# A change to a kernel

A Trainium2 kernel in Tile for eight cores. Each change is traced through the code before it is run; then its result is given, and at the end why.

## The inputs

From the reference program:

~~~python
kernel_name = 'mk_audio_tower_d1_tok_audfeat512_r4_853c15'
~~~

The reference program's inputs, by name, type and shape, before any split over the cores:

~~~text
x: bfloat16 [8, 64, 1000]
L0_tok_W1: bfloat16 [202, 808]
L0_tok_b1: bfloat16 [808]
L0_tok_W2: bfloat16 [808, 128]
L0_tok_b2: bfloat16 [128]
L0_attn_A: bfloat16 [32, 32]
L0_attn_B: bfloat16 [32, 128]
L0_attn_C: bfloat16 [128, 32]
L0_attn_D: bfloat16 [128]
L0_attn_log_dt: bfloat16 [128]
L0_attn_W_out: bfloat16 [128, 128]
L0_attn_b_out: bfloat16 [128]
L0_ffn_Wuz: bfloat16 [256, 128]
L0_ffn_buz: bfloat16 [256]
L0_ffn_Wwz: bfloat16 [256, 256]
L0_ffn_bwz: bfloat16 [256]
L0_ffn_Wur: bfloat16 [256, 128]
L0_ffn_bur: bfloat16 [256]
L0_ffn_Wwr: bfloat16 [256, 256]
L0_ffn_bwr: bfloat16 [256]
L0_ffn_Wu: bfloat16 [256, 128]
L0_ffn_bu: bfloat16 [256]
L0_ffn_Ww: bfloat16 [256, 256]
L0_ffn_bw: bfloat16 [256]
L0_ffn_Wo: bfloat16 [128, 256]
L0_ffn_bo: bfloat16 [128]
~~~

## The kernel

This version passes the check below.

~~~python
import numpy as np
import ml_dtypes
import concourse.bass as bass
import concourse.tile as tile
from concourse import mybir
DT = mybir.dt
AF = mybir.ActivationFunctionType
OP = mybir.AluOpType
ET = mybir.EngineType
F32, F16, BF = DT.float32, DT.float16, DT.bfloat16
L = 320
CHUNKS = [(0, 16), (16, 32), (32, 64), (64, 128), (128, 192), (192, 256), (256, 320)]
NDBL = 19
PI = float(np.pi)
def input_shard_spec():
    return {"x": (("core_a", "core_b", "hbm"), None, None)}
def _dft_table():
    n = np.arange(200)[:, None].astype(np.float64)
    k = np.arange(101)[None, :].astype(np.float64)
    ph = 2 * np.pi * ((n * k) % 200) / 200
    c, s = np.cos(ph), -np.sin(ph)
    s[:, 0] = 0.0
    s[:, 100] = 0.0
    out = np.zeros((128, 2, 2, 2, 101), ml_dtypes.bfloat16)
    for i, m in enumerate((c, s)):
        hi = m.astype(ml_dtypes.bfloat16)
        lo = (m - hi.astype(np.float64)).astype(ml_dtypes.bfloat16)
        for j, w in enumerate((hi, lo)):
            out[:, 0, j, i] = w[:128]
            out[:72, 1, j, i] = w[128:]
    ident = np.eye(128, dtype=ml_dtypes.bfloat16)
    return np.concatenate([ident, out.reshape(128, -1)], axis=1)
def kernel(tc, ins, outs):
    nc = tc.nc
    from contextlib import ExitStack
    with ExitStack() as es:
        sb = es.enter_context(tc.sbuf_pool(name="sb", bufs=1))
        def T(shape, dt, name):
            return sb.tile(shape, dt, name=name)
        mm = nc.tensor.matmul
        V, A_, G = nc.vector, nc.scalar, nc.gpsimd
        table = nc.inline_tensor(_dft_table(), name="dfttab")
        tab = T([128, 128 + 808], BF, "tab")
        x_sb = T([128, 3, 256], BF, "x_sb")
        xr = ins["x"][:, :, :].flatten().rearrange("(t p) -> t p", p=200)
        ld = T([128, 128], BF, "ld")
        a_bf = T([32, 32], BF, "a_bf")
        b_bf = T([32, 128], BF, "b_bf")
        c_bf = T([128, 32], BF, "c_bf")
        d_bf = T([128, 1], BF, "d_bf")
        w1a = T([102, 808], BF, "w1a")
        w1b = T([101, 808], BF, "w1b")
        w2 = T([101, 8, 128], BF, "w2")
        b2bc = T([128, 128], BF, "b2bc")
        bobc = T([128, 128], BF, "bobc")
        wout = T([128, 128], BF, "wout")
        wn = {k: T([128, 2, 256], BF, "wn" + k) for k in "rzc"}
        un = {k: T([128, 2, 128], BF, "un" + k) for k in "rzc"}
        won = T([128, 256], BF, "won")
        biasL = T([128, 3, 256], BF, "biasL")
        boP = T([128, 128], BF, "boP")
        ab16, an16 = T([102, L], F16, "ab16"), T([101, L], F16, "an16")
        ones = T([128, 128], BF, "ones")
        nhalf = T([128, 1], F32, "nhalf")
        tiny = T([128, 1], F32, "tiny")
        G.memset(nhalf[:], -0.5)
        G.memset(tiny[:], 1e-30)
        G.memset(x_sb[:, :, 200:256], 0.0)
        G.memset(x_sb[64:128, 2, 0:200], 0.0)
        G.memset(ab16[96:102, :], 1.0 / 32)
        G.memset(boP[:], 0.0)
        G.memset(biasL[:], 0.0)
        G.memset(ones[:], 1.0)
        suf = {"r": "r", "z": "z", "c": ""}
        sp, ac = nc.sync, nc.scalar
        sp.dma_start(out=ld[:], in_=ins["L0_attn_log_dt"][:].partition_broadcast(128))
        ac.dma_start(out=tab[:], in_=table[:, :])
        sp.dma_start(out=x_sb[:, 0, 0:200], in_=xr[0:128, :])
        sp.dma_start(out=a_bf[:], in_=ins["L0_attn_A"][:, :])
        sp.dma_start(out=x_sb[:, 1, 0:200], in_=xr[128:256, :])
        sp.dma_start(out=x_sb[:64, 2, 0:200], in_=xr[256:320, :])
        ac.dma_start(out=w1b[:], in_=ins["L0_tok_W1"][101:202, :])
        sp.dma_start(out=w1a[0:101, :], in_=ins["L0_tok_W1"][0:101, :])
        sp.dma_start(out=w1a[101:102, :], in_=ins["L0_tok_b1"][:].unsqueeze(0))
        sp.dma_start(out=w2[:], in_=ins["L0_tok_W2"][:, :].rearrange("(c p) d -> p c d", p=101))
        sp.dma_start(out=b2bc[:], in_=ins["L0_tok_b2"][:].partition_broadcast(128))
        sp.dma_start(out=b_bf[:], in_=ins["L0_attn_B"][:, :])
        sp.dma_start(out=wout[:], in_=ins["L0_attn_W_out"][:, :])
        sp.dma_start(out=c_bf[:], in_=ins["L0_attn_C"][:, :])
        sp.dma_start(out=d_bf[:], in_=ins["L0_attn_D"][:].unsqueeze(1))
        sp.dma_start(out=bobc[:], in_=ins["L0_attn_b_out"][:].partition_broadcast(128))
        for k in "rzc":
            sp.dma_start(out=wn[k][:], in_=ins["L0_ffn_Ww" + suf[k]][:, :].rearrange("(h p) d -> p h d", p=128))
            sp.dma_start(out=un[k][:], in_=ins["L0_ffn_Wu" + suf[k]][:, :].rearrange("(h p) d -> p h d", p=128))
        for i, k in enumerate("rzc"):
            sp.dma_start(out=biasL[0:1, i, :], in_=ins["L0_ffn_bu" + suf[k]][:].unsqueeze(0))
            sp.dma_start(out=biasL[1:2, i, :], in_=ins["L0_ffn_bw" + suf[k]][:].unsqueeze(0))
        sp.dma_start(out=won[:], in_=ins["L0_ffn_Wo"][:, :])
        sp.dma_start(out=boP[0:1, :], in_=ins["L0_ffn_bo"][:].unsqueeze(0))
        idb = tab[:, 0:128]
        dft = tab[:, 128:].rearrange("p (k j i f) -> p k j i f", k=2, j=2, i=2)
        id16 = T([128, 128], F16, "id16")
        id32 = T([32, 32], F32, "id32")
        I2 = T([32, 32], F32, "I2")
        pro = ExitStack()
        pp = pro.enter_context(tc.psum_pool(name="pp", bufs=1))
        pR, pP, pX, pRE, pIM, pH0, pH1, pW = [pp.tile([128, 512], F32, name="q" + n) for n in ("R", "P", "X", "RE", "IM", "H0", "H1", "W")]
        e = T([128, 128], F32, "e")
        A_.activation(e[:], ld[:], AF.Exp)
        V.tensor_copy(id32[:], tab[:32, 0:32])
        V.tensor_scalar(I2[:], id32[:], 2.0, None, op0=OP.mult)
        V.tensor_scalar(e[:], e[:], 1e-4, 1.0, op0=OP.max, op1=OP.min)
        dts = T([128, 1], F32, "dts")
        V.reduce_sum(dts[:], e[:], axis=mybir.AxisListType.X)
        mh = T([128, 2], F32, "mh")
        V.tensor_scalar(mh[:, 0:1], dts[:], -0.5 / 128, None, op0=OP.mult)
        V.tensor_scalar(mh[:, 1:2], dts[:], 1.0 / 128, None, op0=OP.mult)
        M = T([32, 32], F32, "M")
        V.scalar_tensor_tensor(M[:], a_bf[:], mh[:32, 0:1], id32[:], op0=OP.mult, op1=OP.add)
        Msq = T([32, 32], F32, "Msq")
        V.tensor_tensor(Msq[:], M[:], M[:], op=OP.mult)
        ss = T([32, 1], F32, "ss")
        V.reduce_sum(ss[:], Msq[:], axis=mybir.AxisListType.X)
        Dr = T([32, 1], F32, "Dr")
        G.tensor_tensor(Dr[:], ss[:], nhalf[:32, :], op=OP.pow)
        Mq = T([32, 32], F32, "Mq")
        V.tensor_scalar(Mq[:], M[:], Dr[:, 0:1], None, op0=OP.mult)
        MqT = T([32, 32], F32, "MqT")
        V.transpose(MqT[:], Mq[:])
        Rm = [T([32, 32], F32, f"Rm{i}") for i in range(3)]
        Pm = [T([32, 32], F32, f"Pm{i}") for i in range(2)]
        qR, qP = pR[:32, 0:32], pP[:32, 0:32]
        mm(qR, MqT[:], MqT[:], start=True, stop=True)
        V.scalar_tensor_tensor(Rm[0][:], qR, -1.0 / 32, id32[:], op0=OP.mult, op1=OP.add)
        V.tensor_tensor(Pm[0][:], Rm[0][:], id32[:], op=OP.add)
        for k in range(NDBL):
            a, b = k % 3, (k + 1) % 3
            mm(qR, Rm[a][:], Rm[a][:], start=True, stop=True)
            V.tensor_copy(Rm[b][:], qR)
            mm(qP, Rm[b][:], Pm[k % 2][:], start=True, stop=True)
            V.tensor_tensor(Pm[1 - k % 2][:], qP, Pm[k % 2][:], op=OP.add)
        P = Pm[NDBL % 2]
        Xm = T([32, 32], F32, "Xm")
        XT = T([32, 32], F32, "XT")
        Zm = T([32, 32], F32, "Zm")
        mm(qR, Mq[:], P[:], start=True, stop=True)
        mm(qP, P[:], Mq[:], start=True, stop=True)
        V.tensor_scalar(Xm[:], qR, 1.0 / 32, None, op0=OP.mult)
        V.tensor_scalar(XT[:], qP, 1.0 / 32, None, op0=OP.mult)
        mm(qR, MqT[:], Xm[:], start=True, stop=True)
        V.tensor_tensor(Zm[:], I2[:], qR, op=OP.subtract)
        mm(qP, Zm[:], XT[:], start=True, stop=True)
        invT = T([32, 32], F32, "invT")
        V.tensor_scalar(invT[:], qP, Dr[:, 0:1], None, op0=OP.mult)
        AbT = T([128, 128], F16, "AbT")
        BbT = T([128, 128], F16, "BbT")
        G.memset(AbT[:], 0.0)
        G.memset(BbT[:], 0.0)
        b32 = T([32, 128], F32, "b32")
        G.tensor_copy(b32[:], b_bf[:])
        pB = pR[:, 64:96]
        mm(pB, b32[:], invT[:], start=True, stop=True)
        V.tensor_scalar(BbT[:, 0:32], pB, mh[:, 1:2], None, op0=OP.mult)
        V.scalar_tensor_tensor(AbT[:32, 0:32], invT[:], 2.0, id32[:], op0=OP.mult, op1=OP.subtract)
        xT = T([128, 2, 384], BF, "xT")
        xb = pX[:, :].bitcast(BF)
        x16 = pX[:, :].bitcast(F16)
        g16 = T([101, 8, L], F16, "g16")
        h = T([128, 3, 128], F32, "h")
        hb2 = T([128, 3, 128], F32, "hb2")
        x1 = T([128, 3, 128], F16, "x1")
        x1T = T([128, 384], F16, "x1T")
        nj = (128, 128, 64)
        def layernorm(dst, src, nm, eng=None):
            n = src.shape[0]
            p0 = src.base_partition() if callable(src.base_partition) else src.base_partition
            st = T([128, 6], F32, "st" + nm)
            ag = T([128, 2], F32, "ag" + nm)
            rs = T([128, 1], F32, "rs" + nm)
            ve = T([128, 1], F32, "ve" + nm)
            sl = slice(p0, p0 + n)
            ops = [
                lambda: V.bn_stats(st[sl, :], src),
                lambda: V.bn_aggr(ag[sl, :], st[sl, :]),
                lambda: V.tensor_scalar(ve[sl, :], ag[sl, 1:2], 1e-5, None, op0=OP.add),
                lambda: G.tensor_tensor(rs[sl, :], ve[sl, :], nhalf[sl, :], op=OP.pow),
                lambda: (eng or V).tensor_scalar(dst, src, ag[sl, 0:1], rs[sl, 0:1], op0=OP.subtract, op1=OP.mult),
            ]
            return ops
        slices = ((0, 128, (0,)), (128, L, (1, 2)))
        f = {}
        for q, (a, b, js) in enumerate(slices):
            for n in ("re2", "im2", "xa", "sx", "sy", "s", "r", "den", "rec", "w", "at", "iq", "m", "q0"):
                f[n, q] = T([101, b - a], F32, f"{n}_{q}")
        def front(q):
            a, b, js = slices[q]
            o = 0 if q == 0 else 256
            n = 128 * len(js)
            for kh in range(2):
                for i, j in enumerate(js):
                    nc.tensor.transpose(xb[:, o + kh * n + i * 128:o + kh * n + i * 128 + 128], x_sb[:, j, kh * 128:kh * 128 + 128], idb)
            A_.activation(xT[:, :, a:a + n], xb[:, o:o + 2 * n].rearrange("p (k c) -> p k c", k=2), AF.Copy)
            RE, IM = pRE[:101, a:b], pIM[:101, a:b]
            for i, dst in enumerate((RE, IM)):
                c = 0
                for kh in range(2):
                    for j in range(2):
                        mm(dst, dft[:, kh, j, i, :], xT[:, kh, a:b], start=(c == 0), stop=(c == 3))
                        c += 1
            A_.activation(f["re2", q][:], RE, AF.Square)
            A_.activation(f["im2", q][:], IM, AF.Square)
            G.tensor_tensor(f["s", q][:], f["re2", q][:], f["im2", q][:], op=OP.add)
            A_.activation(f["xa", q][:], RE, AF.Abs)
        def mid(q):
            a, b, js = slices[q]
            RE, IM = pRE[:101, a:b], pIM[:101, a:b]
            A_.activation(f["r", q][:], f["s", q][:], AF.Sqrt)
            V.scalar_tensor_tensor(f["den", q][:], f["r", q][:], 1e-30, f["xa", q][:], op0=OP.max, op1=OP.add)
            V.reciprocal(f["rec", q][:], f["den", q][:])
            A_.activation(ab16[0:101, a:b], f["r", q][:], AF.Copy, scale=1.0 / 32)
            A_.activation(f["sx", q][:], RE, AF.Sign, bias=tiny[:101, 0:1])
            A_.activation(f["sy", q][:], IM, AF.Sign, bias=tiny[:101, 0:1])
            V.tensor_tensor(f["iq", q][:], IM, f["sx", q][:], op=OP.mult)
            G.tensor_tensor(f["m", q][:], f["sy", q][:], f["sx", q][:], op=OP.mult)
            G.tensor_tensor(f["q0", q][:], f["sy", q][:], f["m", q][:], op=OP.subtract)
            V.tensor_tensor(f["w", q][:], f["iq", q][:], f["rec", q][:], op=OP.mult)
        def back(q):
            a, b, js = slices[q]
            A_.activation(f["at", q][:], f["w", q][:], AF.Arctan)
            V.scalar_tensor_tensor(an16[:, a:b], f["q0", q][:], PI / 4, f["at", q][:], op0=OP.mult, op1=OP.add)
            for m in range(8):
                pm = (pH0, pH1)[m % 2][:101, 0:b - a]
                mm(pm, w1a[:, m * 101:(m + 1) * 101], ab16[:, a:b], start=True, stop=False)
                mm(pm, w1b[:, m * 101:(m + 1) * 101], an16[:, a:b], start=False, stop=True)
                er = T([101, b - a], F32, f"er{q}{m}")
                A_.activation(er[:], pm, AF.Erf, scale=float(32 / np.sqrt(2)))
                V.scalar_tensor_tensor(g16[:, m, a:b], er[:], 1.0, pm, op0=OP.add, op1=OP.mult)
            for j in js:
                n = nj[j]
                ph = (pRE, pIM, pH0)[j][:n, 384:512] if j < 2 else pH0[:n, 0:128]
                for m in range(8):
                    mm(ph, g16[:, m, j * 128:j * 128 + n], w2[:, m, :], start=(m == 0), stop=(m == 7))
                V.scalar_tensor_tensor(h[:n, j, :], ph, 16.0, b2bc[:n, :], op0=OP.mult, op1=OP.add)
                for g in layernorm(x1[:n, j, :], h[:n, j, :], f"a{j}"):
                    g()
                G.tensor_tensor(hb2[:n, j, :], h[:n, j, :], bobc[:n, :], op=OP.add)
                nc.tensor.transpose(x16[:, j * 128:j * 128 + n], x1[:n, j, :], id16[:n, :n])
                A_.activation(x1T[:, j * 128:j * 128 + n], x16[:, j * 128:j * 128 + n], AF.Copy)
        front(0)
        V.tensor_scalar(w1b[:], w1b[:], 1.0 / 16, None, op0=OP.mult)
        front(1)
        mid(0)
        mid(1)
        G.tensor_copy(id16[:], idb)
        back(0)
        back(1)
        W = {}
        wb = pW[:, :].bitcast(BF)
        for k in "rzc":
            W[k] = T([128, 2, 256], BF, "W" + k)
            for ih in range(2):
                for oh in range(2):
                    nc.tensor.transpose(wb[:, ih * 256 + oh * 128:ih * 256 + oh * 128 + 128], wn[k][:, oh, ih * 128:(ih + 1) * 128], idb)
            A_.activation(W[k][:].rearrange("p a b -> p (a b)"), wb[:, 0:512], AF.Copy)
        UW = T([128, 3, 256], BF, "UW")
        for i, k in enumerate("rzc"):
            for oh in range(2):
                nc.tensor.transpose(wb[:, i * 256 + oh * 128:i * 256 + oh * 128 + 128], un[k][:, oh, :], idb)
        A_.activation(UW[:].rearrange("p a b -> p (a b)"), wb[:, 0:768], AF.Copy)
        WoT = T([128, 2, 128], BF, "WoT")
        wtT = T([128, 128], BF, "wtT")
        for kh in range(2):
            nc.tensor.transpose(wb[:, kh * 128:kh * 128 + 128], won[:, kh * 128:(kh + 1) * 128], idb)
        nc.tensor.transpose(wb[:, 256:384], wout[:], idb)
        A_.activation(WoT[:].rearrange("p a b -> p (a b)"), wb[:, 0:256], AF.Copy)
        A_.activation(wtT[:], wb[:, 256:384], AF.Copy)
        WDT = T([128, 128], F16, "WDT")
        d32 = T([128, 1], F32, "d32")
        V.tensor_copy(d32[:], d_bf[:])
        V.tensor_scalar(WDT[:], wtT[:], d32[:, 0:1], None, op0=OP.mult)
        WCT = T([128, 128], F16, "WCT")
        G.memset(WCT[:], 0.0)
        mm(pW[:32, 256:384], c_bf[:], wtT[:], start=True, stop=True)
        V.tensor_copy(WCT[:32, :], pW[:32, 256:384])
        for j in range(3):
            n = nj[j]
            mm(pW[:n, 384:512], x1T[:, j * 128:j * 128 + n], WDT[:], start=True, stop=True)
            V.tensor_tensor(hb2[:n, j, :], pW[:n, 384:512], hb2[:n, j, :], op=OP.add)
        pro.close()
        ps = es.enter_context(tc.psum_pool(name="ps", bufs=1))
        RR = ps.tile([128, 2, 512], F32, name="RR")
        CC = ps.tile([128, 2, 512], F32, name="CC")
        ZZ = ps.tile([128, 2, 512], F32, name="ZZ")
        U = ps.tile([128, 512], F32, name="U")
        X = ps.tile([128, 512], F32, name="X")
        PB = {k: (b[:, 0, :], b[:, 1, :]) for k, b in (("r", RR), ("c", CC), ("z", ZZ))}
        mm(U[:, 0:L], BbT[:], x1T[:, 0:L], start=True, stop=True)
        S = T([128, 384], F16, "S")
        G.memset(S[:], 0.0)
        hist = T([128, L + 1, 4], F32, "hist")
        V.memset(hist[:, 0, :], 0.0)
        hv = lambda t: hist[:, t, :].rearrange("p (m i) -> p m i", i=2)[:, :, 1]
        hs16 = T([128, 2, 384], F16, "hs16")
        G.memset(hs16[:], 0.0)
        WS = T([128, 2, 256], F16, "WS")
        two = lambda n, dt: [T([128, 2], dt, n + str(i)) for i in range(2)]
        z, rh = two("z", F32), two("rh", F16)
        four = lambda n: [T([128, 2, 2], F32, n + str(i)) for i in range(2)]
        om, cv = four("om"), four("cv")
        for t in om:
            G.memset(t[:], 0.0)
        flat = lambda x: x[:].rearrange("p m i -> p (m i)")
        c16 = two("c16", F16)
        vp = [T([128, 2, 2], F16, f"vp{i}") for i in range(2)]
        h1 = T([128, 3, 128], F32, "h1")
        x2 = [T([128, 128], F16, f"x2_{i}") for i in range(2)]
        for t in x2:
            G.memset(t[:], 0.0)
        x2T = [T([128, 64], F16, f"x2T_{i}") for i in range(2)]
        o32 = T([128, 128], F32, "o32")
        mine = T([128, 3, 128], BF, "mine")
        G.memset(mine[:], 0.0)
        started = set()
        def wmm(bank, col, w, kh, m, rhs):
            mm(bank[m][:, col:col + 1], w[:, kh, m * 128:(m + 1) * 128], rhs, start=False, stop=True, skip_group_check=True)
        def ssm_mm(k):
            if 0 < k < L:
                mm(U[:, k:k + 1], AbT[:], S[:, k - 1:k], start=False, stop=True, skip_group_check=True)
        def ssm_act(k):
            if k < L:
                A_.activation(S[:, k:k + 1], U[:, k:k + 1], AF.Tanh)
        def bulk(ci, which):
            t0, t1 = CHUNKS[ci]
            for i, k in enumerate("rzc"):
                if k not in which:
                    continue
                for m in range(2):
                    bk = PB[k][m]
                    st = (k, m) not in started
                    started.add((k, m))
                    mm(bk[:, t0:t1], UW[:, i, m * 128:(m + 1) * 128], x2T[ci % 2][:, 0:t1 - t0], start=st, stop=False, skip_group_check=True)
                    mm(bk[:, t0:t1], biasL[:, i, m * 128:(m + 1) * 128], ones[:, 0:t1 - t0], start=False, stop=True, skip_group_check=True)
        def post(ci):
            t0, t1 = CHUNKS[ci]
            j = t0 // 128
            p1 = t1 - j * 128
            p0 = 0 if t1 <= 32 else t0 - j * 128
            sl = slice(p0, p1)
            hh = h1[sl, j, :]
            xx = x2[ci % 2]
            ln = layernorm(xx[sl, :], hh, f"b{ci}", G)
            off = t0 - j * 128
            def a_mm():
                mm(X[:, 0:128], S[:, j * 128:(j + 1) * 128], WCT[:], start=True, stop=True)
            def a_add():
                V.tensor_tensor(hh, X[sl, 0:128], hb2[sl, j, :], op=OP.add)
            def tr():
                mm(X[:, 0:t1 - t0], xx[:], id16[:, off:off + t1 - t0], start=True, stop=True)
            def cp():
                A_.activation(x2T[ci % 2][:, 0:t1 - t0], X[:, 0:t1 - t0], AF.Copy)
            return [
                [("pe", a_mm), ("dve", a_add)],
                [("dve", ln[0])],
                [("dve", ln[1])],
                [("dve", ln[2])],
                [("pool", ln[3]), ("pool", ln[4])],
                [("pe", tr)],
                [("act", cp), ("pe", lambda: bulk(ci, "r"))],
                [("pe0", lambda: bulk(ci, "c")), ("pe", lambda: bulk(ci, "z"))],
            ]
        def outp(t0, t1):
            j = t0 // 128
            sl = slice(t0 - j * 128, t1 - j * 128)
            def cv():
                A_.activation(hs16[:, :, t0:t1], hist[:, t0 + 1:t1 + 1, :].rearrange("p t (m i) -> p m t i", i=2)[:, :, :, 1], AF.Copy)
            def om_():
                for kh in range(2):
                    mm(X[:, 0:128], hs16[:, kh, j * 128:(j + 1) * 128], WoT[:, kh, :], start=(kh == 0), stop=False)
                mm(X[:, 0:128], ones[:], boP[:], start=False, stop=True)
            def sg():
                A_.activation(o32[sl, :], X[sl, 0:128], AF.Sigmoid)
            def ad():
                G.tensor_tensor(mine[sl, j, :], o32[sl, :], h1[sl, j, :], op=OP.add)
            return [[("act", cv)], [("pe", om_)], [("act", sg)], [("pool", ad)]]
        sched = {}
        def place(start, items):
            for i, it in enumerate(items):
                for slot, f in it:
                    sched.setdefault((start + i, slot), []).append(f)
        def run(t, slot):
            for f in sched.get((t, slot), []):
                f()
        with tc.manual_schedule(engines={ET.PE, ET.Activation, ET.DVE, ET.Pool}):
            nssm = CHUNKS[0][1]
            for k in range(nssm):
                ssm_mm(k)
                ssm_act(k)
            for it in post(0):
                for s in ("act", "pe", "pe0", "dve", "dve0", "pool"):
                    for slot, f in it:
                        if slot == s:
                            f()
            cur = nssm
            ci = 1
            tnow = 0
            for ci in range(1, len(CHUNKS)):
                done = (CHUNKS[ci][1] - nssm + 1) // 2
                place(done, post(ci))
            for t0 in range(0, 256, 64):
                place(t0 + 66 if t0 + 66 + 4 <= L else L, outp(t0, t0 + 64))
            for t in range(L):
                a, b = t % 2, 1 - t % 2
                RP = slice(408 + 2 * a, 410 + 2 * a)
                if t > 0:
                    for kh in range(2):
                        for m in range(2):
                            wmm(PB["r"], t, WS, kh, m, c16[b][:, kh:kh + 1])
                    ssm_act(cur)
                    cur += 1
                    for kh in range(2):
                        V.tensor_tensor(vp[b][:, kh, 1:2], om[b][:, kh, 1:2], c16[b][:, kh:kh + 1], op=OP.mult)
                    V.tensor_tensor_scan(hist[:, t, :], flat(om[b]), flat(cv[b]), 0.0, op0=OP.mult, op1=OP.add)
                    for kh, m in ((0, 1), (1, 0), (1, 1)):
                        wmm(PB["z"], t, W["z"], kh, m, vp[b][:, kh, 0:1])
                    ssm_mm(cur)
                    for kh in range(2):
                        for m in range(2):
                            wmm(PB["z"], t, W["z"], kh, m, vp[b][:, kh, 1:2])
                    A_.activation(RR[:, 0, RP], RR[:, :, t], AF.Sigmoid)
                    ssm_act(cur)
                    cur += 1
                    run(t, "dve0")
                    V.tensor_tensor(rh[a][:], RR[:, 0, RP], hv(t), op=OP.mult)
                A_.activation(om[a][:, 0, 1:2], ZZ[:, 0, t:t + 1], AF.Sigmoid, scale=-1.0)
                A_.activation(z[a][:], ZZ[:, :, t], AF.Sigmoid)
                A_.activation(om[a][:, 1, 1:2], ZZ[:, 1, t:t + 1], AF.Sigmoid, scale=-1.0)
                G.tensor_tensor(vp[a][:, :, 0], z[a][:], hv(t), op=OP.mult)
                G.tensor_tensor(cv[a][:, :, 1], z[a][:], hv(t), op=OP.mult)
                run(t, "pool")
                run(t, "pe0")
                ssm_mm(cur)
                if t > 0:
                    for m in range(2):
                        for kh in range(2):
                            wmm(PB["c"], t, W["c"], kh, m, rh[a][:, kh:kh + 1])
                if t < L - 1:
                    A_.activation(WS[:, 0, 192:256], W["r"][:, 0, 192:256], AF.Copy, scale=om[a][:, 0, 1:2])
                run(t, "act")
                for m in range(2):
                    A_.activation(c16[a][:, m:m + 1], PB["c"][m][:, t:t + 1], AF.Tanh)
                A_.activation(cv[a][:, :, 0], CC[:, :, t], AF.Tanh)
                run(t, "pe")
                if t < L - 1:
                    run(t, "dve")
                    V.tensor_scalar(WS[:, 0, 0:192], W["r"][:, 0, 0:192], om[a][:, 0, 1:2], None, op0=OP.mult)
                    V.tensor_scalar(WS[:, 1, :], W["r"][:, 1, :], om[a][:, 1, 1:2], None, op0=OP.mult)
                    for kh in range(2):
                        for m in range(2):
                            wmm(PB["r"], t + 1, W["r"], kh, m, vp[a][:, kh, 0:1])
                    wmm(PB["z"], t + 1, W["z"], 0, 0, vp[a][:, 0, 0:1])
                else:
                    run(t, "dve")
            a = (L - 1) % 2
            V.tensor_tensor_scan(hist[:, L, :], flat(om[a]), flat(cv[a]), 0.0, op0=OP.mult, op1=OP.add)
            for t in range(L, L + 8):
                for s in ("pe0", "act", "pe", "dve", "dve0", "pool"):
                    run(t, s)
            for it in outp(256, 320):
                for slot, f in it:
                    f()
        every = T([128, 8, 384], BF, "every")
        with tc.collective(replica_groups=[list(range(8))], shared_outs=[every[:]], sems=1) as cc:
            (recv,) = cc.sems
            cc.remote_dma_broadcast_einops(every[:], mine[:].rearrange("p a b -> p (a b)"), remote_sem=recv, repeat="R p f -> S p R f")
            cc.wait_inc(recv, 16, acquire=[every[:]])
        out = outs[0]
        ev = every[:].rearrange("p r (j d) -> p r j d", j=3)
        for j in range(2):
            (nc.sync if j else nc.scalar).dma_start(out=out[:, j * 128:(j + 1) * 128, :].rearrange("r p d -> p r d"), in_=ev[:, :, j, :])
        nc.sync.dma_start(out=out[:, 256:320, :].rearrange("r p d -> p r d"), in_=ev[:64, :, 2, :])
~~~

## The check

Each version is built for the chip and then run in the instruction-level simulator with its race detector on. The run must end, and the outputs must be finite and agree with the reference within bounds. A version can fail by a data race, a semaphore race, a deadlock, NaN or inf, wrong values, a read of memory that it has not written, or a refusal by the build. The simulator fills memory that was never written with NaN and refuses most reads of bytes that still belong to an earlier tile. Tile gives a tile its slot at its first write; tiles of one tag take their slots in the order in which the code first writes them, while other ready work may be reordered; a deadlock over slots is found when the kernel is built. The race detector takes semaphore waits and drains, with what follows from them, as order. Queue order serves between TensorE's matmuls and transposes, except in the row-tile case below; on another engine it does not order a compute instruction's write after an earlier compute instruction's read, whatever the distance. It also counts as data races, when nothing orders them, two engines on one PSUM bank and 32-partition quadrant, reads included; two matmuls from different row tiles of one tiling mode into one bank and quadrant; and two Pool instructions in which different Q7 cores both read or both write the same 16 partitions, the cores being counted from each operand's start partition. A wait on an engine's compute instruction covers its earlier compute instructions. Most reads of SBUF or PSUM bytes last written under another tensor's name are refused, padding included.

## Change 1, to the kernel above

~~~diff
--- before.py
+++ after.py
@@ -79,7 +79,7 @@
         sp.dma_start(out=a_bf[:], in_=ins["L0_attn_A"][:, :])
         sp.dma_start(out=x_sb[:, 1, 0:200], in_=xr[128:256, :])
         sp.dma_start(out=x_sb[:64, 2, 0:200], in_=xr[256:320, :])
-        ac.dma_start(out=w1b[:], in_=ins["L0_tok_W1"][101:202, :])
+        sp.dma_start(out=w1b[:], in_=ins["L0_tok_W1"][101:202, :])
         sp.dma_start(out=w1a[0:101, :], in_=ins["L0_tok_W1"][0:101, :])
         sp.dma_start(out=w1a[101:102, :], in_=ins["L0_tok_b1"][:].unsqueeze(0))
         sp.dma_start(out=w2[:], in_=ins["L0_tok_W2"][:, :].rearrange("(c p) d -> p c d", p=101))
@@ -102,69 +102,76 @@
         id16 = T([128, 128], F16, "id16")
         id32 = T([32, 32], F32, "id32")
         I2 = T([32, 32], F32, "I2")
+        pk = es.enter_context(tc.psum_pool(name="pk", bufs=1))
+        U = pk.tile([128, 512], F32, name="U")
+        X = pk.tile([128, 512], F32, name="X")
         pro = ExitStack()
         pp = pro.enter_context(tc.psum_pool(name="pp", bufs=1))
-        pR, pP, pX, pRE, pIM, pH0, pH1, pW = [pp.tile([128, 512], F32, name="q" + n) for n in ("R", "P", "X", "RE", "IM", "H0", "H1", "W")]
-        e = T([128, 128], F32, "e")
-        A_.activation(e[:], ld[:], AF.Exp)
-        V.tensor_copy(id32[:], tab[:32, 0:32])
-        V.tensor_scalar(I2[:], id32[:], 2.0, None, op0=OP.mult)
-        V.tensor_scalar(e[:], e[:], 1e-4, 1.0, op0=OP.max, op1=OP.min)
-        dts = T([128, 1], F32, "dts")
-        V.reduce_sum(dts[:], e[:], axis=mybir.AxisListType.X)
-        mh = T([128, 2], F32, "mh")
-        V.tensor_scalar(mh[:, 0:1], dts[:], -0.5 / 128, None, op0=OP.mult)
-        V.tensor_scalar(mh[:, 1:2], dts[:], 1.0 / 128, None, op0=OP.mult)
-        M = T([32, 32], F32, "M")
-        V.scalar_tensor_tensor(M[:], a_bf[:], mh[:32, 0:1], id32[:], op0=OP.mult, op1=OP.add)
-        Msq = T([32, 32], F32, "Msq")
-        V.tensor_tensor(Msq[:], M[:], M[:], op=OP.mult)
-        ss = T([32, 1], F32, "ss")
-        V.reduce_sum(ss[:], Msq[:], axis=mybir.AxisListType.X)
-        Dr = T([32, 1], F32, "Dr")
-        G.tensor_tensor(Dr[:], ss[:], nhalf[:32, :], op=OP.pow)
-        Mq = T([32, 32], F32, "Mq")
-        V.tensor_scalar(Mq[:], M[:], Dr[:, 0:1], None, op0=OP.mult)
-        MqT = T([32, 32], F32, "MqT")
-        V.transpose(MqT[:], Mq[:])
+        pR, pP, pRE, pIM, pH0, pH1 = [pp.tile([128, 512], F32, name="q" + n) for n in ("R", "P", "RE", "IM", "H0", "H1")]
+        plan = []
+        def at(t, *fns):
+            for fn in fns:
+                plan.append((t, len(plan), fn))
+        e, dts, mh = T([128, 128], F32, "e"), T([128, 1], F32, "dts"), T([128, 2], F32, "mh")
+        M, Msq, Mq, MqT, Xm, XT, Zm, invT = [T([32, 32], F32, n) for n in ("M", "Msq", "Mq", "MqT", "Xm", "XT", "Zm", "invT")]
+        ss, Dr = T([32, 1], F32, "ss"), T([32, 1], F32, "Dr")
         Rm = [T([32, 32], F32, f"Rm{i}") for i in range(3)]
         Pm = [T([32, 32], F32, f"Pm{i}") for i in range(2)]
+        AbT, BbT = T([128, 128], F16, "AbT"), T([128, 128], F16, "BbT")
+        b32 = T([32, 128], F32, "b32")
         qR, qP = pR[:32, 0:32], pP[:32, 0:32]
-        mm(qR, MqT[:], MqT[:], start=True, stop=True)
-        V.scalar_tensor_tensor(Rm[0][:], qR, -1.0 / 32, id32[:], op0=OP.mult, op1=OP.add)
-        V.tensor_tensor(Pm[0][:], Rm[0][:], id32[:], op=OP.add)
-        for k in range(NDBL):
-            a, b = k % 3, (k + 1) % 3
-            mm(qR, Rm[a][:], Rm[a][:], start=True, stop=True)
-            V.tensor_copy(Rm[b][:], qR)
-            mm(qP, Rm[b][:], Pm[k % 2][:], start=True, stop=True)
-            V.tensor_tensor(Pm[1 - k % 2][:], qP, Pm[k % 2][:], op=OP.add)
-        P = Pm[NDBL % 2]
-        Xm = T([32, 32], F32, "Xm")
-        XT = T([32, 32], F32, "XT")
-        Zm = T([32, 32], F32, "Zm")
-        mm(qR, Mq[:], P[:], start=True, stop=True)
-        mm(qP, P[:], Mq[:], start=True, stop=True)
-        V.tensor_scalar(Xm[:], qR, 1.0 / 32, None, op0=OP.mult)
-        V.tensor_scalar(XT[:], qP, 1.0 / 32, None, op0=OP.mult)
-        mm(qR, MqT[:], Xm[:], start=True, stop=True)
-        V.tensor_tensor(Zm[:], I2[:], qR, op=OP.subtract)
-        mm(qP, Zm[:], XT[:], start=True, stop=True)
-        invT = T([32, 32], F32, "invT")
-        V.tensor_scalar(invT[:], qP, Dr[:, 0:1], None, op0=OP.mult)
-        AbT = T([128, 128], F16, "AbT")
-        BbT = T([128, 128], F16, "BbT")
+        AX = mybir.AxisListType.X
         G.memset(AbT[:], 0.0)
         G.memset(BbT[:], 0.0)
-        b32 = T([32, 128], F32, "b32")
-        G.tensor_copy(b32[:], b_bf[:])
+        at(11.1, lambda: A_.activation(e[:], ld[:], AF.Exp),
+           lambda: V.tensor_copy(id32[:], tab[:32, 0:32]),
+           lambda: V.tensor_scalar(e[:], e[:], 1e-4, 1.0, op0=OP.max, op1=OP.min),
+           lambda: V.reduce_sum(dts[:], e[:], axis=AX),
+           lambda: V.tensor_scalar(mh[:, 0:1], dts[:], -0.5 / 128, None, op0=OP.mult),
+           lambda: V.scalar_tensor_tensor(M[:], a_bf[:], mh[:32, 0:1], id32[:], op0=OP.mult, op1=OP.add),
+           lambda: V.tensor_tensor(Msq[:], M[:], M[:], op=OP.mult),
+           lambda: V.reduce_sum(ss[:], Msq[:], axis=AX),
+           lambda: G.tensor_tensor(Dr[:], ss[:], nhalf[:32, :], op=OP.pow))
+        at(13.5, lambda: V.tensor_scalar(mh[:, 1:2], dts[:], 1.0 / 128, None, op0=OP.mult),
+           lambda: V.tensor_scalar(I2[:], id32[:], 2.0, None, op0=OP.mult))
+        at(14.1, lambda: V.tensor_scalar(Mq[:], M[:], Dr[:, 0:1], None, op0=OP.mult),
+           lambda: V.transpose(MqT[:], Mq[:]))
+        TA = 14.7
+        at(TA, lambda: mm(qR, MqT[:], MqT[:], start=True, stop=True),
+           lambda: V.scalar_tensor_tensor(Rm[0][:], qR, -1.0 / 32, id32[:], op0=OP.mult, op1=OP.add),
+           lambda: V.tensor_tensor(Pm[0][:], Rm[0][:], id32[:], op=OP.add))
+        DA = 0.604
+        def dbl(k):
+            a, b = k % 3, (k + 1) % 3
+            t = TA + DA * (k + 1)
+            at(t, lambda: mm(qR, Rm[a][:], Rm[a][:], start=True, stop=True))
+            if k > 0:
+                upd(k - 1, t + 0.01)
+            at(t + 0.29, lambda: V.tensor_copy(Rm[b][:], qR))
+        def upd(k, t):
+            b = (k + 1) % 3
+            at(t, lambda: mm(qP, Rm[b][:], Pm[k % 2][:], start=True, stop=True))
+            at(t + 0.3, lambda: V.tensor_tensor(Pm[1 - k % 2][:], qP, Pm[k % 2][:], op=OP.add))
+        for k in range(NDBL):
+            dbl(k)
+        TE = TA + DA * (NDBL + 1)
+        upd(NDBL - 1, TE)
+        P = Pm[NDBL % 2]
         pB = pR[:, 64:96]
-        mm(pB, b32[:], invT[:], start=True, stop=True)
-        V.tensor_scalar(BbT[:, 0:32], pB, mh[:, 1:2], None, op0=OP.mult)
-        V.scalar_tensor_tensor(AbT[:32, 0:32], invT[:], 2.0, id32[:], op0=OP.mult, op1=OP.subtract)
+        at(TE + 0.6, lambda: mm(qR, Mq[:], P[:], start=True, stop=True),
+           lambda: mm(qP, P[:], Mq[:], start=True, stop=True),
+           lambda: V.tensor_scalar(Xm[:], qR, 1.0 / 32, None, op0=OP.mult),
+           lambda: V.tensor_scalar(XT[:], qP, 1.0 / 32, None, op0=OP.mult))
+        at(TE + 1.2, lambda: mm(qR, MqT[:], Xm[:], start=True, stop=True),
+           lambda: V.tensor_tensor(Zm[:], I2[:], qR, op=OP.subtract))
+        at(TE + 1.8, lambda: mm(qP, Zm[:], XT[:], start=True, stop=True),
+           lambda: V.tensor_scalar(invT[:], qP, Dr[:, 0:1], None, op0=OP.mult))
+        at(TE + 2.4, lambda: mm(pB, b32[:], invT[:], start=True, stop=True),
+           lambda: V.scalar_tensor_tensor(AbT[:32, 0:32], invT[:], 2.0, id32[:], op0=OP.mult, op1=OP.subtract),
+           lambda: V.tensor_scalar(BbT[:, 0:32], pB, mh[:, 1:2], None, op0=OP.mult))
+        TS = TE + 3.1
         xT = T([128, 2, 384], BF, "xT")
-        xb = pX[:, :].bitcast(BF)
-        x16 = pX[:, :].bitcast(F16)
+        xb = X[:, :].bitcast(BF)
         g16 = T([101, 8, L], F16, "g16")
         h = T([128, 3, 128], F32, "h")
         hb2 = T([128, 3, 128], F32, "hb2")
@@ -192,111 +199,118 @@
         for q, (a, b, js) in enumerate(slices):
             for n in ("re2", "im2", "xa", "sx", "sy", "s", "r", "den", "rec", "w", "at", "iq", "m", "q0"):
                 f[n, q] = T([101, b - a], F32, f"{n}_{q}")
-        def front(q):
+        def dftmm(dst, i, a, b):
+            c = 0
+            for kh in range(2):
+                for j in range(2):
+                    mm(dst, dft[:, kh, j, i, :], xT[:, kh, a:b], start=(c == 0), stop=(c == 3))
+                    c += 1
+        def tok(q, tx, tc_, td, tq, ts, tr, txa, tsx, tsy, tden, tiq, trec, tw, tat, tan, tab_):
             a, b, js = slices[q]
-            o = 0 if q == 0 else 256
-            n = 128 * len(js)
+            o, n = (0, 128) if q == 0 else (256, 256)
+            RE, IM = pRE[:101, a:b], pIM[:101, a:b]
+            F = lambda nm: f[nm, q][:]
             for kh in range(2):
                 for i, j in enumerate(js):
-                    nc.tensor.transpose(xb[:, o + kh * n + i * 128:o + kh * n + i * 128 + 128], x_sb[:, j, kh * 128:kh * 128 + 128], idb)
-            A_.activation(xT[:, :, a:a + n], xb[:, o:o + 2 * n].rearrange("p (k c) -> p k c", k=2), AF.Copy)
-            RE, IM = pRE[:101, a:b], pIM[:101, a:b]
-            for i, dst in enumerate((RE, IM)):
-                c = 0
-                for kh in range(2):
-                    for j in range(2):
-                        mm(dst, dft[:, kh, j, i, :], xT[:, kh, a:b], start=(c == 0), stop=(c == 3))
-                        c += 1
-            A_.activation(f["re2", q][:], RE, AF.Square)
-            A_.activation(f["im2", q][:], IM, AF.Square)
-            G.tensor_tensor(f["s", q][:], f["re2", q][:], f["im2", q][:], op=OP.add)
-            A_.activation(f["xa", q][:], RE, AF.Abs)
-        def mid(q):
+                    at(tx[i], lambda kh=kh, i=i, j=j: nc.tensor.transpose(xb[:, o + kh * n + i * 128:o + kh * n + i * 128 + 128], x_sb[:, j, kh * 128:kh * 128 + 128], idb))
+            at(tc_, lambda: A_.activation(xT[:, :, a:a + n], xb[:, o:o + 2 * n].rearrange("p (k c) -> p k c", k=2), AF.Copy))
+            at(td, lambda: dftmm(RE, 0, a, b), lambda: dftmm(IM, 1, a, b))
+            at(tq, lambda: A_.activation(F("re2"), RE, AF.Square), lambda: A_.activation(F("im2"), IM, AF.Square))
+            at(ts, lambda: (V if q == 0 else G).tensor_tensor(F("s"), F("re2"), F("im2"), op=OP.add))
+            at(txa, lambda: A_.activation(F("xa"), RE, AF.Abs))
+            at(tr, lambda: A_.activation(F("r"), F("s"), AF.Sqrt))
+            at(tsx, lambda: A_.activation(F("sx"), RE, AF.Sign, bias=tiny[:101, 0:1]))
+            at(tsy, lambda: A_.activation(F("sy"), IM, AF.Sign, bias=tiny[:101, 0:1]),
+               lambda: G.tensor_tensor(F("m"), F("sy"), F("sx"), op=OP.mult),
+               lambda: G.tensor_tensor(F("q0"), F("sy"), F("m"), op=OP.subtract))
+            at(tab_, lambda: A_.activation(ab16[0:101, a:b], F("r"), AF.Copy, scale=1.0 / 32))
+            at(tden, lambda: V.scalar_tensor_tensor(F("den"), F("r"), 1e-30, F("xa"), op0=OP.max, op1=OP.add))
+            at(tiq, lambda: V.tensor_tensor(F("iq"), IM, F("sx"), op=OP.mult))
+            for i, t in enumerate(trec):
+                at(t, lambda i=i: V.reciprocal(f["rec", q][:, i * 64:i * 64 + 64], f["den", q][:, i * 64:i * 64 + 64]))
+            at(tw, lambda: V.tensor_tensor(F("w"), F("iq"), F("rec"), op=OP.mult))
+            at(tat, lambda: A_.activation(F("at"), F("w"), AF.Arctan))
+            at(tan, lambda: V.scalar_tensor_tensor(an16[:, a:b], F("q0"), PI / 4, F("at"), op0=OP.mult, op1=OP.add))
+        def w1(q, t0, dt_, lag):
             a, b, js = slices[q]
-            RE, IM = pRE[:101, a:b], pIM[:101, a:b]
-            A_.activation(f["r", q][:], f["s", q][:], AF.Sqrt)
-            V.scalar_tensor_tensor(f["den", q][:], f["r", q][:], 1e-30, f["xa", q][:], op0=OP.max, op1=OP.add)
-            V.reciprocal(f["rec", q][:], f["den", q][:])
-            A_.activation(ab16[0:101, a:b], f["r", q][:], AF.Copy, scale=1.0 / 32)
-            A_.activation(f["sx", q][:], RE, AF.Sign, bias=tiny[:101, 0:1])
-            A_.activation(f["sy", q][:], IM, AF.Sign, bias=tiny[:101, 0:1])
-            V.tensor_tensor(f["iq", q][:], IM, f["sx", q][:], op=OP.mult)
-            G.tensor_tensor(f["m", q][:], f["sy", q][:], f["sx", q][:], op=OP.mult)
-            G.tensor_tensor(f["q0", q][:], f["sy", q][:], f["m", q][:], op=OP.subtract)
-            V.tensor_tensor(f["w", q][:], f["iq", q][:], f["rec", q][:], op=OP.mult)
-        def back(q):
-            a, b, js = slices[q]
-            A_.activation(f["at", q][:], f["w", q][:], AF.Arctan)
-            V.scalar_tensor_tensor(an16[:, a:b], f["q0", q][:], PI / 4, f["at", q][:], op0=OP.mult, op1=OP.add)
             for m in range(8):
-                pm = (pH0, pH1)[m % 2][:101, 0:b - a]
-                mm(pm, w1a[:, m * 101:(m + 1) * 101], ab16[:, a:b], start=True, stop=False)
-                mm(pm, w1b[:, m * 101:(m + 1) * 101], an16[:, a:b], start=False, stop=True)
+                pm = (pH0, pH1, pRE, pIM)[m % 4][:101, 0:b - a]
                 er = T([101, b - a], F32, f"er{q}{m}")
-                A_.activation(er[:], pm, AF.Erf, scale=float(32 / np.sqrt(2)))
-                V.scalar_tensor_tensor(g16[:, m, a:b], er[:], 1.0, pm, op0=OP.add, op1=OP.mult)
-            for j in js:
-                n = nj[j]
-                ph = (pRE, pIM, pH0)[j][:n, 384:512] if j < 2 else pH0[:n, 0:128]
-                for m in range(8):
-                    mm(ph, g16[:, m, j * 128:j * 128 + n], w2[:, m, :], start=(m == 0), stop=(m == 7))
-                V.scalar_tensor_tensor(h[:n, j, :], ph, 16.0, b2bc[:n, :], op0=OP.mult, op1=OP.add)
-                for g in layernorm(x1[:n, j, :], h[:n, j, :], f"a{j}"):
-                    g()
-                G.tensor_tensor(hb2[:n, j, :], h[:n, j, :], bobc[:n, :], op=OP.add)
-                nc.tensor.transpose(x16[:, j * 128:j * 128 + n], x1[:n, j, :], id16[:n, :n])
-                A_.activation(x1T[:, j * 128:j * 128 + n], x16[:, j * 128:j * 128 + n], AF.Copy)
-        front(0)
-        V.tensor_scalar(w1b[:], w1b[:], 1.0 / 16, None, op0=OP.mult)
-        front(1)
-        mid(0)
-        mid(1)
-        G.tensor_copy(id16[:], idb)
-        back(0)
-        back(1)
-        W = {}
-        wb = pW[:, :].bitcast(BF)
-        for k in "rzc":
-            W[k] = T([128, 2, 256], BF, "W" + k)
+                at(t0 + dt_ * m, lambda m=m, pm=pm: mm(pm, w1a[:, m * 101:(m + 1) * 101], ab16[:, a:b], start=True, stop=False),
+                   lambda m=m, pm=pm: mm(pm, w1b[:, m * 101:(m + 1) * 101], an16[:, a:b], start=False, stop=True))
+                at(t0 + dt_ * m + 0.4, lambda pm=pm, er=er: A_.activation(er[:], pm, AF.Erf, scale=float(32 / np.sqrt(2))))
+                at(t0 + dt_ * m + lag, lambda m=m, pm=pm, er=er: V.scalar_tensor_tensor(g16[:, m, a:b], er[:], 1.0, pm, op0=OP.add, op1=OP.mult))
+        def w2ln(j, t):
+            n = nj[j]
+            ph = (pH0, pH1, pRE)[j][:n, 384:512]
+            tb = X[:, 448:512].bitcast(F16)
+            for m in range(8):
+                at(t, lambda m=m: mm(ph, g16[:, m, j * 128:j * 128 + n], w2[:, m, :], start=(m == 0), stop=(m == 7)))
+            ln = layernorm(x1[:n, j, :], h[:n, j, :], f"a{j}")
+            at(t + 1.1, lambda: V.scalar_tensor_tensor(h[:n, j, :], ph, 16.0, b2bc[:n, :], op0=OP.mult, op1=OP.add))
+            at(t + 1.5, ln[0], lambda: G.tensor_tensor(hb2[:n, j, :], h[:n, j, :], bobc[:n, :], op=OP.add))
+            at(t + 1.9, ln[1])
+            at(t + 2.2, ln[2], ln[3])
+            at(t + 3.0, ln[4])
+            at(t + 3.5, lambda: nc.tensor.transpose(tb[:, 0:n], x1[:n, j, :], id16[:n, :n]),
+               lambda: A_.activation(x1T[:, j * 128:j * 128 + n], tb[:, 0:n], AF.Copy))
+        def hbd(j, t):
+            n = nj[j]
+            at(t, lambda: mm(X[:n, 384:512], x1T[:, j * 128:j * 128 + n], WDT[:], start=True, stop=True),
+               lambda: V.tensor_tensor(hb2[:n, j, :], X[:n, 384:512], hb2[:n, j, :], op=OP.add))
+        tok(0, tx=(11.9,), tc_=12.3, td=12.8, tq=13.65, ts=13.97, txa=13.9, tr=14.25, tsx=15.5, tsy=16.2, tab_=16.25,
+            tden=TA + DA + 0.35, tiq=TA + DA * 5 + 0.3, trec=(TA + DA * 2 + 0.35, TA + DA * 3 + 0.35), tw=TA + DA * 5 + 0.35, tat=18.2, tan=TA + DA * 7 + 0.35)
+        tok(1, tx=(13.0, 13.1), tc_=13.3, td=13.7, tq=15.55, ts=15.6, txa=16.9, tr=16.4, tsx=17.0, tsy=18.7, tab_=18.5,
+            tden=TA + DA * 6 + 0.35, tiq=TA + DA * 6 + 0.36, trec=(TA + DA * 8 + 0.35, TA + DA * 13 + 0.35, TA + DA * 14 + 0.35),
+            tw=TA + DA * 15 + 0.35, tat=TA + DA * 15 + 0.8, tan=TA + DA * 16 + 0.35)
+        at(13.4, lambda: V.tensor_scalar(w1b[:], w1b[:], 1.0 / 16, None, op0=OP.mult))
+        at(15.0, lambda: G.tensor_copy(id16[:], idb))
+        at(18.0, lambda: G.tensor_copy(b32[:], b_bf[:]))
+        w1(0, TA + DA * 8 - 0.1, DA / 2, 0.85)
+        w2ln(0, TA + DA * 13 + 0.15)
+        w1(1, TA + DA * 17, 0.43, 0.9)
+        TB1 = TA + DA * 17 + 4.4
+        w2ln(1, TB1)
+        w2ln(2, TB1 + 0.9)
+        W = {k: T([128, 2, 256], BF, "W" + k) for k in "rzc"}
+        UW = T([128, 3, 256], BF, "UW")
+        WoT, wtT = T([128, 2, 128], BF, "WoT"), T([128, 128], BF, "wtT")
+        WDT, WCT = T([128, 128], F16, "WDT"), T([128, 128], F16, "WCT")
+        d32 = T([128, 1], F32, "d32")
+        def wprep(k, t):
             for ih in range(2):
                 for oh in range(2):
-                    nc.tensor.transpose(wb[:, ih * 256 + oh * 128:ih * 256 + oh * 128 + 128], wn[k][:, oh, ih * 128:(ih + 1) * 128], idb)
-            A_.activation(W[k][:].rearrange("p a b -> p (a b)"), wb[:, 0:512], AF.Copy)
-        UW = T([128, 3, 256], BF, "UW")
-        for i, k in enumerate("rzc"):
-            for oh in range(2):
-                nc.tensor.transpose(wb[:, i * 256 + oh * 128:i * 256 + oh * 128 + 128], un[k][:, oh, :], idb)
-        A_.activation(UW[:].rearrange("p a b -> p (a b)"), wb[:, 0:768], AF.Copy)
-        WoT = T([128, 2, 128], BF, "WoT")
-        wtT = T([128, 128], BF, "wtT")
-        for kh in range(2):
-            nc.tensor.transpose(wb[:, kh * 128:kh * 128 + 128], won[:, kh * 128:(kh + 1) * 128], idb)
-        nc.tensor.transpose(wb[:, 256:384], wout[:], idb)
-        A_.activation(WoT[:].rearrange("p a b -> p (a b)"), wb[:, 0:256], AF.Copy)
-        A_.activation(wtT[:], wb[:, 256:384], AF.Copy)
-        WDT = T([128, 128], F16, "WDT")
-        d32 = T([128, 1], F32, "d32")
-        V.tensor_copy(d32[:], d_bf[:])
-        V.tensor_scalar(WDT[:], wtT[:], d32[:, 0:1], None, op0=OP.mult)
-        WCT = T([128, 128], F16, "WCT")
-        G.memset(WCT[:], 0.0)
-        mm(pW[:32, 256:384], c_bf[:], wtT[:], start=True, stop=True)
-        V.tensor_copy(WCT[:32, :], pW[:32, 256:384])
-        for j in range(3):
-            n = nj[j]
-            mm(pW[:n, 384:512], x1T[:, j * 128:j * 128 + n], WDT[:], start=True, stop=True)
-            V.tensor_tensor(hb2[:n, j, :], pW[:n, 384:512], hb2[:n, j, :], op=OP.add)
-        pro.close()
-        ps = es.enter_context(tc.psum_pool(name="ps", bufs=1))
-        RR = ps.tile([128, 2, 512], F32, name="RR")
-        CC = ps.tile([128, 2, 512], F32, name="CC")
-        ZZ = ps.tile([128, 2, 512], F32, name="ZZ")
-        U = ps.tile([128, 512], F32, name="U")
-        X = ps.tile([128, 512], F32, name="X")
-        PB = {k: (b[:, 0, :], b[:, 1, :]) for k, b in (("r", RR), ("c", CC), ("z", ZZ))}
-        mm(U[:, 0:L], BbT[:], x1T[:, 0:L], start=True, stop=True)
+                    at(t + 0.11 * (2 * ih + oh), lambda ih=ih, oh=oh: nc.tensor.transpose(xb[:, ih * 256 + oh * 128:ih * 256 + oh * 128 + 128], wn[k][:, oh, ih * 128:(ih + 1) * 128], idb))
+            at(t + 0.7, lambda: A_.activation(W[k][:].rearrange("p a b -> p (a b)"), xb[:, 0:512], AF.Copy))
+        def uprep(t):
+            for i, k in enumerate("rzc"):
+                for oh in range(2):
+                    at(t + 0.11 * (2 * i + oh), lambda i=i, k=k, oh=oh: nc.tensor.transpose(xb[:, i * 256 + oh * 128:i * 256 + oh * 128 + 128], un[k][:, oh, :], idb))
+            at(t + 0.9, lambda: A_.activation(UW[:].rearrange("p a b -> p (a b)"), xb[:, 0:768], AF.Copy))
+        def oprep(t):
+            for kh in range(2):
+                at(t, lambda kh=kh: nc.tensor.transpose(xb[:, kh * 128:kh * 128 + 128], won[:, kh * 128:(kh + 1) * 128], idb))
+            at(t, lambda: nc.tensor.transpose(xb[:, 256:384], wout[:], idb))
+            at(t + 0.6, lambda: A_.activation(wtT[:], xb[:, 256:384], AF.Copy),
+               lambda: A_.activation(WoT[:].rearrange("p a b -> p (a b)"), xb[:, 0:256], AF.Copy),
+               lambda: G.tensor_copy(d32[:], d_bf[:]))
+            at(t + 1.0, lambda: mm(X[:32, 256:384], c_bf[:], wtT[:], start=True, stop=True))
+            at(t + 1.1, lambda: G.tensor_scalar(WDT[:], wtT[:], d32[:, 0:1], None, op0=OP.mult))
+            at(t + 1.35, lambda: V.tensor_copy(WCT[:32, :], X[:32, 256:384]))
+        wprep("r", 21.3)
+        wprep("z", 22.7)
+        wprep("c", 24.1)
+        uprep(25.4)
+        oprep(27.2)
+        hbd(0, TS + 0.6)
+        hbd(1, TB1 + 5.0)
+        hbd(2, TB1 + 5.6)
+        uB = lambda a, b: mm(U[:, a:b], BbT[:], x1T[:, a:b], start=(a == 0), stop=True, skip_group_check=True)
+        at(TS, lambda: uB(0, 128))
+        at(TB1 + 5.5, lambda: uB(128, L))
         S = T([128, 384], F16, "S")
         G.memset(S[:], 0.0)
+        G.memset(WCT[:], 0.0)
         hist = T([128, L + 1, 4], F32, "hist")
         V.memset(hist[:, 0, :], 0.0)
         hv = lambda t: hist[:, t, :].rearrange("p (m i) -> p m i", i=2)[:, :, 1]
@@ -390,11 +404,18 @@
         def run(t, slot):
             for f in sched.get((t, slot), []):
                 f()
+        nssm = CHUNKS[0][1]
+        for k in range(nssm):
+            at(TS + 0.4 + 0.424 * k, lambda k=k: ssm_mm(k), lambda k=k: ssm_act(k))
         with tc.manual_schedule(engines={ET.PE, ET.Activation, ET.DVE, ET.Pool}):
-            nssm = CHUNKS[0][1]
-            for k in range(nssm):
-                ssm_mm(k)
-                ssm_act(k)
+            for t, _, fn in sorted(plan, key=lambda p: p[:2]):
+                fn()
+            pro.close()
+            ps = es.enter_context(tc.psum_pool(name="ps", bufs=1))
+            RR = ps.tile([128, 2, 512], F32, name="RR")
+            CC = ps.tile([128, 2, 512], F32, name="CC")
+            ZZ = ps.tile([128, 2, 512], F32, name="ZZ")
+            PB = {k: (b[:, 0, :], b[:, 1, :]) for k, b in (("r", RR), ("c", CC), ("z", ZZ))}
             for it in post(0):
                 for s in ("act", "pe", "pe0", "dve", "dve0", "pool"):
                     for slot, f in it:
~~~

### Trace

1. The diff in order.
 - `w1b` load: moved from `ac` to `sp`.
 - PSUM: `pk` holds `U` and `X`. `pp` shrinks to R, P, RE, IM, H0, H1. Names `pX`, `pW`, `x16`, `wb` go.
 - Inverse chain: becomes timed `at(t, ...)` lambdas with `dbl`/`upd`, where the P product lags one trip.
 - Token front: becomes `tok`, `w1`, `w2ln`, `hbd`; `w1` rotates over four banks, and reciprocals are cut in 64-column pieces.
 - Weight preparation: moves to `X` through `wprep`, `uprep`, `oprep`; `WDT` and `d32` go to Pool; `s` for q=0 goes to DVE.
 - `U`: filled by two `uB` calls, 0:128 and 128:320.
 - First 16 state steps: enter the plan. The plan is sorted and run inside `manual_schedule`, then `pp` closes and `ps` opens with RR, CC, ZZ.

2. `w1b` load. Only the issuing queue changes. Its first consumer is the in-place scale at 13.4, emitted after the load. Tile orders the two; closed.

3. PSUM space. `pk` takes 2 banks and `pp` 6, total 8. After `pro.close()`, `ps` takes 3 × 2 = 6 beside `pk`, total 8. All `pp` accesses are emitted before the close, since the plan loop precedes it, and RR, CC, ZZ are first written in `bulk` afterwards. So the releases depend only on earlier instructions and no slot cycle forms.

4. Late binding. Could a lambda see a rebound name? Loop variables are bound by defaults (`m=m, pm=pm, er=er`, `kh=kh, i=i, j=j`, `lambda k=k`). `a`, `b`, `ph`, `ln`, `n` are locals of `dbl`, `upd`, `tok`, `w2ln`. The kernel-level `f` is rebound by `for slot, f in it:`, but that runs after the plan, so `F = lambda nm: f[nm, q][:]` still sees the dict. `PB` is bound before the first `bulk`. Closed.

5. Inverse chain times: TA = 14.7, DA = 0.604, TE = 26.78, TS = 29.88. At 11.1, Exp through `Dr` run in dependency order; at 14.1 `Mq` and `MqT`; at 14.7 `Rm[0]`, `Pm[0]`.
 Trip k=0: square at 15.304, `Rm[1]` at 15.594. Trip k=1 at 15.908: square of `Rm[1]`, then `upd(0)` at 15.918 reads `Rm[1]`, `Pm[0]`; `Rm[2]` at 16.198, `Pm[1]` at 16.218.
 Trip k=9 at 20.74: squares `Rm[0]`; `upd(8)` reads `Rm[0]` and `Pm[0]`, writes `Pm[1]` at 21.05; the copy at 21.03 writes `Rm[1]`. No live buffer is overwritten.
 Last, k=18 at 26.176: copy to `Rm[1]` at 26.466; `upd(18, TE)` reads `Rm[1]` and writes `Pm[1]` at 27.08. `P = Pm[19 % 2]` is `Pm[1]`, read at 27.38.

6. Tail. `Xm` and `XT` at 27.38, `Zm` at 27.98, `invT` at 28.58, `AbT` and `BbT` at 29.18. `b32` is written at 18.0 and `mh[:, 1:2]` at 13.5. The two memsets of AbT and BbT are emitted before the plan. Every read follows its writer.

7. `tok(0)`. Transposes at 11.9 into `xb` 0:256, copy 12.3, DFT 12.8, squares 13.65, `xa` 13.9, `s` 13.97, `r` 14.25, `sx` 15.5, `den` 15.654, `sy` 16.2, `ab16` 16.25. Reciprocals 16.258 and 16.862 cover 2 × 64 = 128. `iq` 18.02, `w` 18.07, Arctan 18.2, `an16` 19.278. `m` and `q0` follow `sy` at 16.2, after `sx`. Good.

8. `tok(1)`. Transposes at 13.0 and 13.1 fill `xb` 256:768, copied at 13.3; DFT 13.7, squares 15.55, `s` 15.6, `r` 16.4, `xa` 16.9, `sx` 17.0, `ab16` 18.5, `den` 18.674, `iq` 18.684, `sy` 18.7. Reciprocals 19.882, 22.902, 23.506 cover 3 × 64 = 192. `w` 24.11, Arctan 24.56, `an16` 24.714. The DFT's `start` at 13.7 lands in the bank holding q=0 results still to be read. The Trainium skill's PSUM page says `first_mm` clears bits and not data outside its output, and the q=0 groups are complete. Closed.

9. `w1` on pRE and pIM. Does it overwrite live spectra? `w1(0)` starts 19.432; m=2 and m=3 reach pRE and pIM at 20.036 and 20.338. Last reads of RE and IM for either slice are at 18.70. m=4 returns to pH0 at 20.64, after m=0's DVE read at 20.282. Last `g16` write for q=0 is 22.396; `w2ln(0)` starts 22.702.
 `w1(1)` starts 24.968, after `an16` at 24.714; reuse gap 1.72 exceeds lag 0.9. Its last `g16` write is 28.878, before TB1 = 29.368. `w2ln(0)`'s `h` is read at 23.802, before pH0 is restarted. Each group's matmuls share one time and consecutive indices, so none is split.

10. Bank `X`. `wprep` transposes at 21.3, 22.7, 24.1 are copied at 22.0, 23.4, 24.8. `uprep` writes 25.4 to 25.95 and is copied at 26.3. Between them, at 26.202, `w2ln(0)` transposes into `X[:, 448:512]` as F16, 128 elements. Does it hit `xb` 0:768? Those are fp32 columns 0:384, so the data are disjoint, and a transpose changes only bits elsewhere; nothing there accumulates.
 `oprep`: transposes 27.2, copies 27.8, C matmul into 256:384 at 28.2 (fp32 columns beyond the 0:192 already copied), `WDT` 28.3, `WCT` 28.55.
 `hbd(0)` at 30.48 uses 384:512. Transposes into 448:512 follow at 32.868 and 33.768, each copied at once; `hbd(1)` is at 34.368, `hbd(2)` at 34.968. `X` is one tensor throughout, so Tile serializes same-bank accesses by different engines.

11. New Pool operands. `d32`, `d_bf`, `wtT` and `WDT` are SBUF, all starting at partition 0, so core mapping agrees. `tensor_scalar` on Pool with [P,1] scalars is already used by `post`'s layernorm. No Pool operand is in PSUM. DVE's `s` has two SBUF inputs in one starting quadrant.

12. Split `U`. `uB(0, 128)` at 29.88 has `start=True`: it clears the whole bank's bits on all four quadrants and sets columns 0:128. State steps run k=0 at 30.28, k=8 at 33.672, k=15 at 36.64, accumulating on columns 1 to 15, whose bits are set. `uB(128, L)` at 34.868 has `start=False`; bits on 128:320 are still clear, so by the skill's PSUM rule it overwrites. Had it used `start=True`, the bits of 0:128 would be lost; it does not. `x1T` is written at 26.202, 32.868 and 33.768, before each use. Closed.

13. After the plan, `post(0)` reads S, WCT, hb2, `X`, id16; all are complete. `bulk` starts each RR, CC, ZZ bank afresh, so stale `pp` bits do not matter. The body of `manual_schedule` is not printed; nothing printed forbids closing or opening a pool inside it, which remains a small uncertainty.

14. Weighing. Every emitted read has an earlier writer under the same name, and banks total eight in both phases. The riskiest new access is `uB(128, L)` without `start`, closed by `start=(a == 0)` on the first call, which cleared the bank. Forecast: the version should pass.

Verdict before the run: it passes the check (chance of passing: 86 in 100).

### Result

The version passed the check.

## Why change 1 passed

A near version read memory that it had not written, or went out of bounds:

~~~text
concourse.bass_interp.WorkerFailure: Worker process crashed during simulation: 1 (exit code 1), 2 (exit code 1), 3 (exit code 1), 4 (exit code 1), 5 (exit code 1), 6 (exit code 1), 7 (exit code 1), 8 (exit code 1)
Worker 1 raised RuntimeError: Attempt to read data for sbuf tensor s_0_213 (id: 68) accessed memory that's uninitialized
(The other workers' errors are in this exception's `raised`, and on stderr.)
~~~

From that version to this one:

~~~diff
--- before.py
+++ after.py
@@ -235,5 +235,5 @@
             a, b, js = slices[q]
             for m in range(8):
-                pm = (pH0, pH1)[m % 2][:101, 0:b - a]
+                pm = (pH0, pH1, pRE, pIM)[m % 4][:101, 0:b - a]
                 er = T([101, b - a], F32, f"er{q}{m}")
                 at(t0 + dt_ * m, lambda m=m, pm=pm: mm(pm, w1a[:, m * 101:(m + 1) * 101], ab16[:, a:b], start=True, stop=False),
@@ -243,6 +243,6 @@
         def w2ln(j, t):
             n = nj[j]
-            ph = (pRE, pIM, pH0)[j][:n, 384:512]
-            tb = (pRE, pIM, pH0)[j][:, 0:64].bitcast(F16)
+            ph = (pH0, pH1, pRE)[j][:n, 384:512]
+            tb = X[:, 448:512].bitcast(F16)
             for m in range(8):
                 at(t, lambda m=m: mm(ph, g16[:, m, j * 128:j * 128 + n], w2[:, m, :], start=(m == 0), stop=(m == 7)))
@@ -259,8 +259,8 @@
             at(t, lambda: mm(X[:n, 384:512], x1T[:, j * 128:j * 128 + n], WDT[:], start=True, stop=True),
                lambda: V.tensor_tensor(hb2[:n, j, :], X[:n, 384:512], hb2[:n, j, :], op=OP.add))
-        tok(0, tx=(11.9,), tc_=12.3, td=12.8, tq=13.65, ts=14.2, txa=13.9, tr=14.0, tsx=15.5, tsy=16.2, tab_=16.25,
-            tden=TA + DA + 0.35, tiq=TA + DA * 5 + 0.3, trec=(TA + DA * 2 + 0.35, TA + DA * 3 + 0.35), tw=TA + DA * 5 + 0.35, tat=17.9, tan=TA + DA * 7 + 0.35)
-        tok(1, tx=(13.0, 13.1), tc_=13.3, td=13.7, tq=15.55, ts=15.6, txa=16.9, tr=16.4, tsx=18.6, tsy=18.7, tab_=18.5,
-            tden=TA + DA * 6 + 0.35, tiq=TA + DA * 13 + 0.35, trec=(TA + DA * 8 + 0.35, TA + DA * 13 + 0.35, TA + DA * 14 + 0.35),
+        tok(0, tx=(11.9,), tc_=12.3, td=12.8, tq=13.65, ts=13.97, txa=13.9, tr=14.25, tsx=15.5, tsy=16.2, tab_=16.25,
+            tden=TA + DA + 0.35, tiq=TA + DA * 5 + 0.3, trec=(TA + DA * 2 + 0.35, TA + DA * 3 + 0.35), tw=TA + DA * 5 + 0.35, tat=18.2, tan=TA + DA * 7 + 0.35)
+        tok(1, tx=(13.0, 13.1), tc_=13.3, td=13.7, tq=15.55, ts=15.6, txa=16.9, tr=16.4, tsx=17.0, tsy=18.7, tab_=18.5,
+            tden=TA + DA * 6 + 0.35, tiq=TA + DA * 6 + 0.36, trec=(TA + DA * 8 + 0.35, TA + DA * 13 + 0.35, TA + DA * 14 + 0.35),
             tw=TA + DA * 15 + 0.35, tat=TA + DA * 15 + 0.8, tan=TA + DA * 16 + 0.35)
         at(13.4, lambda: V.tensor_scalar(w1b[:], w1b[:], 1.0 / 16, None, op0=OP.mult))
~~~

In `tok` the emission order is the sort key, so a read must sort after its write. The case the near version got wrong is the q=0 magnitude. `tok(0, ...)` has `tq=13.65`, `ts=13.97` and `tr=14.25`: the squares come first, then `F("s")` on DVE, then `A_.activation(F("r"), F("s"), AF.Sqrt)`. `for t, _, fn in sorted(plan, key=lambda p: p[:2])` keeps that order.

The near version had `ts=14.2` and `tr=14.0`, so the Sqrt was emitted 0.2 before the add that writes `f["s", 0]`. That tile is named `s_0`, and the message names `s_0_213` as uninitialized, which fits this pair exactly. Tile derives dependencies from the traced accesses, so a read emitted before its only write has no producer to wait for. That rule rests on the code's sort and the language of traced dependencies; the message confirms the outcome. In the former kernel `front(0)` wrote `s` before `mid(0)` read it, by plain program order.

The same diff removes two later faults, behind the one the message reports: `tat=17.9` sorted before `tw` at 18.07, and with two banks `pm` was reused after 0.604 for q=0, under the lag of 0.85, and after 0.86 for q=1, under the lag of 0.9. The other writer-before-reader times in `tok`, `w1` and `w2ln` hold in this version. The second `uB` call has `start=False`, so it leaves the bits of columns 0:128 set.

The trace in hindsight. The forecast was right. Step 7 decided it: it set `s` at 13.97 before `r` at 14.25, the exact order the near version reversed, though step 14 named `uB(128, L)` as the riskiest access rather than this 0.28 margin. One phrase in step 9 is a slip: at 23.802 `ph` is read and `h` is written, so its conclusion about pH0 stands. The recounted times (TE 26.78, TS 29.88, TB1 29.368, the `w1` reuse gap 1.72 against lag 0.9) agree. Step 13 rested on the unprinted body of `manual_schedule`; the pass settles that closing `pp` and opening `ps` inside it is accepted here by the build and the simulator. Behaviour on a chip: not run.

To carry over. When straight-line code becomes a list sorted by hand-written times, check for every tile that its writer's time sorts before each reader's, because the sorted order is the order in which dependencies are traced.
